# A change to a kernel

A Trainium2 kernel in Tile. Each change is traced through the code before it is run; then its result is given, and at the end why.

## The kernel

This version passes the check below.

~~~python
import heapq
from contextlib import ExitStack
import concourse.bass as bass
import concourse.tile as tile
from concourse import bass_isa, mybir
from concourse._compat import with_exitstack
from concourse.masks import make_identity
F32 = mybir.dt.float32
BF16 = mybir.dt.bfloat16
U32 = mybir.dt.uint32
AF = mybir.ActivationFunctionType
ALU = mybir.AluOpType
AX = mybir.AxisListType
P = 128
C = 256
NK = C // P
TOK = 4096
NT = TOK // P
CH = 4
NCHUNK = NT // CH
CW = CH * P
G = 32
GC = C // G
ROW = 64
CODES = 1024
CK = 32
HEADS = 4
DH = 32
URGENT = 3000
LAG1, LEN1 = 0.06, 0.6
LAGR = 0.03
LAG2 = 0.17
LAG3 = 0.06
@with_exitstack
def kernel_body(
    ctx: ExitStack,
    tc: tile.TileContext,
    x, xT, emb, emb_rows, wf, bf, wg, bg, wh, bh,
    w1, b1, w2, b2, w3, b3,
    w_qkv, w_out, b_out, gamma, beta,
    out,
):
    nc = tc.nc
    nb = x.shape[0]
    ctx.enter_context(nc.allow_non_contiguous_dma(reason="small weight vectors"))
    const = ctx.enter_context(tc.tile_pool(name="const", bufs=1))
    xa = ctx.enter_context(tc.tile_pool(name="xa", bufs=3))
    xm = ctx.enter_context(tc.tile_pool(name="xm", bufs=3))
    xb = ctx.enter_context(tc.tile_pool(name="xb", bufs=5))
    s1p = ctx.enter_context(tc.tile_pool(name="s1p", bufs=2))
    s2p = ctx.enter_context(tc.tile_pool(name="s2p", bufs=1))
    s3p = ctx.enter_context(tc.tile_pool(name="s3p", bufs=2))
    wts = ctx.enter_context(tc.tile_pool(name="wts", bufs=1))
    small = ctx.enter_context(tc.tile_pool(name="small", bufs=2))
    dram = ctx.enter_context(tc.tile_pool(name="dram", bufs=2, space=bass.MemoryType.DRAM))
    ps_m = ctx.enter_context(tc.tile_pool(name="ps_m", bufs=4, space=bass.MemoryType.PSUM))
    ps_w = ctx.enter_context(tc.tile_pool(name="ps_w", bufs=2, space=bass.MemoryType.PSUM))
    def bank(name):
        return ps_m.tile([P, 512], F32, tag="pm", name=name)
    def wide(name):
        return ps_w.tile([P, 1024], F32, tag="pw", name=name)
    ident = const.tile([P, P], F32, name="ident")
    make_identity(nc, ident)
    def blocks(name, size, value):
        t = const.tile([P, P], F32, name=name)
        nc.gpsimd.memset(t, value)
        v = t.rearrange("p (g c) -> p g c", c=size)
        n = P // size
        nc.gpsimd.affine_select(
            out=v, in_=v, compare_op=ALU.is_ge, fill=0.0, base=0,
            pattern=[[-size, n], [0, size]], channel_multiplier=1,
        )
        nc.gpsimd.affine_select(
            out=v, in_=v, compare_op=ALU.is_ge, fill=0.0, base=size - 1,
            pattern=[[size, n], [0, size]], channel_multiplier=-1,
        )
        return t
    gmat = blocks("gmat", GC, 1.0 / GC)
    ngmat = const.tile([P, P], F32, name="ngmat")
    nc.vector.tensor_scalar(ngmat, gmat, -1.0, None, ALU.mult)
    dmat = const.tile([P, P], F32, name="dmat")
    nc.vector.tensor_tensor(dmat, ident, gmat, ALU.subtract)
    hmask = blocks("hmask", DH, 1.0)
    neg_mat = s1p.tile([P, P], F32, tag="t4", name="neg_mat", bufs=5)
    nc.vector.memset(neg_mat, -1.0)
    neg32 = const.tile([P, 32], F32, name="neg32")
    nc.vector.memset(neg32, -1.0)
    half = const.tile([P, 1], F32, name="half")
    nc.vector.memset(half, 0.5)
    mhalf = const.tile([P, 4], F32, name="mhalf")
    nc.vector.memset(mhalf, -0.5)
    eps5 = const.tile([P, 1], F32, name="eps5")
    nc.vector.memset(eps5, 1e-5)
    PARTS = 3
    ones3 = const.tile([P, P], BF16, name="ones3")
    nc.gpsimd.memset(ones3, 0.0)
    nc.gpsimd.memset(ones3[0:PARTS, :], 1.0)
    below = const.tile([P, PARTS - 1], F32, name="below")
    nc.gpsimd.memset(below, 1.0)
    nc.gpsimd.affine_select(
        out=below, in_=below, compare_op=ALU.is_ge, fill=0.0, base=-1,
        pattern=[[-1, PARTS - 1]], channel_multiplier=1,
    )
    def row_tile(name):
        t = const.tile([P, 2, C], BF16, name=name)
        nc.gpsimd.memset(t, 0.0)
        return t
    h_row, qv_row, x_row = row_tile("h_row"), row_tile("qv_row"), row_tile("x_row")
    def put_row(dst, v, weight, tag, plus=None):
        v3 = small.tile([P, NK, PARTS], F32, tag="v3", name=f"v3_{tag}")
        nc.scalar.copy(v3, v.unsqueeze(2).to_broadcast([P, NK, PARTS]))
        pb = bank(f"prow_{tag}")
        weight(pb[:PARTS, :C], v3, plus)
        row = small.tile([PARTS, C], F32, tag="prow", name=f"row_{tag}", bufs=1)
        nc.scalar.copy(row, pb[:PARTS, :C])
        for n in range(PARTS - 1):
            top = small.tile([PARTS, C], BF16, tag="ptop", name=f"top_{tag}_{n}", bufs=1)
            nc.gpsimd.tensor_copy(top, row)
            off = small.tile([PARTS, C], F32, tag="poff", name=f"off_{tag}_{n}", bufs=1)
            nc.gpsimd.tensor_tensor(off, top, below[0:PARTS, n : n + 1].to_broadcast([PARTS, C]), ALU.mult)
            nc.gpsimd.tensor_tensor(row, row, off, ALU.subtract)
        nc.gpsimd.tensor_copy(dst[0:PARTS, :, :], row.unsqueeze(1).to_broadcast([PARTS, 2, C]))
    def by_weight(w):
        def make(out, v3, plus):
            for k in range(NK):
                nc.tensor.matmul(
                    out, lhsT=v3[:, k, :], rhs=w[:, k, :], start=(k == 0), stop=(plus is None and k == NK - 1),
                    skip_group_check=True,
                )
            for k in range(NK if plus is not None else 0):
                nc.tensor.matmul(
                    out[:, k * P : (k + 1) * P], lhsT=plus[:, k, :], rhs=ident, start=False, stop=(k == NK - 1),
                    skip_group_check=True,
                )
        return make
    def by_identity(out, v3, plus):
        for k in range(NK):
            nc.tensor.matmul(out[:, k * P : (k + 1) * P], lhsT=v3[:, k, :], rhs=ident, start=True, stop=True)
    e_raw = s2p.tile([P, NK, CODES], F32, tag="x0b", name="e_raw", bufs=2)
    nc.sync.dma_start(out=e_raw, in_=emb.rearrange("(k p) n -> p k n", p=P))
    e2 = const.tile([P, NK, CODES], F32, name="e2")
    nc.scalar.mul(e2, e_raw, 2.0)
    e_sq = s2p.tile([P, NK, CODES], F32, tag="x2b", name="e_sq", bufs=2)
    nc.vector.tensor_tensor(e_sq, e_raw, e_raw, ALU.mult)
    ne2 = const.tile([P, CODES], F32, name="ne2")
    for hf in range(2):
        pe = bank(f"pe_{hf}")
        for k in range(NK):
            nc.tensor.matmul(
                pe, lhsT=neg_mat, rhs=e_sq[:, k, hf * 512 : (hf + 1) * 512],
                start=(k == 0), stop=(k == NK - 1),
            )
        nc.scalar.copy(ne2[:, hf * 512 : (hf + 1) * 512], pe)
    def load_wfg(t):
        nc.sync.dma_start(out=t[:, :, 0:CK], in_=wf.rearrange("(k p) n -> p k n", p=P))
        nc.sync.dma_start(out=t[:, :, CK : 2 * CK], in_=wg.rearrange("(k p) n -> p k n", p=P))
    w_src = w_qkv.rearrange("(k p) (s n) -> p k s n", p=P, s=3)
    gam = s3p.tile([P, C], F32, tag="v2", name="gam", bufs=5)
    nc.scalar.dma_start(out=gam, in_=gamma.rearrange("(o n) -> o n", o=1).to_broadcast([P, C]))
    def centred(src, name):
        t = const.tile([P, 2, C], F32, name=name)
        nc.scalar.dma_start(out=t[:, 0, :], in_=src)
        m = small.tile([P, 1], F32, tag="cen", name=f"cen_{name}")
        nc.vector.tensor_reduce(m, t[:, 0, :], AX.X, ALU.add)
        nc.vector.tensor_scalar(m, m, -1.0 / C, None, ALU.mult)
        nc.vector.tensor_scalar(t[:, 0, :], t[:, 0, :], m, None, ALU.add)
        nc.vector.tensor_tensor(t[:, 1, :], t[:, 0, :], gam, ALU.mult)
        return t
    wo2 = centred(w_out, "wo2")
    bo2 = centred(b_out.rearrange("(o n) -> o n", o=1).to_broadcast([P, C]), "bo2")
    nc.vector.tensor_scalar(bo2, bo2, float(DH ** 0.5 / HEADS), None, ALU.mult)
    bfg = const.tile([P, 1], F32, name="bfg")
    for n, v in enumerate((bf, bf, bg, bg)):
        nc.scalar.dma_start(out=bfg[n * CK : (n + 1) * CK, :], in_=v.rearrange("(n o) -> n o", o=1))
    bh3 = const.tile([P, NK, PARTS], F32, name="bh3")
    for n in range(PARTS):
        nc.scalar.dma_start(out=bh3[:, :, n], in_=bh.rearrange("(k p) -> p k", p=P))
    one = const.tile([P, 1], F32, name="one")
    nc.vector.memset(one, 1.0)
    bet = const.tile([P, NK], F32, name="bet")
    nc.scalar.dma_start(out=bet, in_=beta.rearrange("(k p) -> p k", p=P))
    wrow_raw = const.tile([P, NK, 4], F32, name="wrow_raw")
    for n, w in enumerate((w1, w2, w3)):
        nc.scalar.dma_start(out=wrow_raw[:, :, n : n + 1], in_=w.rearrange("(k p o) -> p k o", p=P, o=1))
    wrow_n = const.tile([P, NK, P], F32, name="wrow_n")
    nc.vector.memset(wrow_n, 0.0)
    brow = const.tile([P, 1], F32, name="brow")
    nc.vector.memset(brow, 0.0)
    for n, bias in enumerate((b1, b2, b3)):
        for j in range(4):
            col = 32 * j + n
            nc.scalar.dma_start(out=brow[col : col + 1, :], in_=bias.rearrange("(n o) -> n o", o=1))
    attn = []
    for n in range(2):
        t = const.tile([P, CH, P], F32, name=f"attn_{n}")
        nc.vector.memset(t, 0.0)
        attn.append(t)
    m8s = []
    for n in range(4):
        t = const.tile([P, 8], F32, name=f"m8_{n}")
        nc.vector.memset(t, 3.0e38)
        m8s.append(t)
    def stats_tile(name):
        return small.tile([P, NK, NCHUNK, 6], F32, tag="gn_st", name=name, bufs=3)
    def chunk_stats(st, xt, ch):
        for k in range(NK):
            nc.vector.bn_stats(st[:, k, ch, :], xt[:, k, :])
    def gn_finish(st, kind, b):
        tag = f"{kind}_{b}"
        mv = small.tile([P, NK, 2], F32, tag="gn_mv", name=f"mv_{tag}")
        for k in range(NK):
            nc.vector.bn_aggr(mv[:, k, :], st[:, k, :, :].rearrange("p c s -> p (c s)"))
        mean = mv[:, :, 0]
        pg = bank(f"pg_{tag}")
        nc.tensor.matmul(pg[:, 0:NK], lhsT=dmat, rhs=mean, start=True, stop=True)
        nc.tensor.matmul(pg[:, NK : 2 * NK], lhsT=ngmat, rhs=mean, start=True, stop=True)
        d2 = small.tile([P, NK], F32, tag="gn_d", name=f"d_{tag}")
        nc.scalar.activation(d2, pg[:, 0:NK], AF.Square)
        pv = bank(f"pv_{tag}")
        nc.tensor.matmul(pv[:, 0:NK], lhsT=gmat, rhs=mv[:, :, 1], start=True, stop=False)
        nc.tensor.matmul(pv[:, 0:NK], lhsT=gmat, rhs=d2, start=False, stop=True)
        scale = small.tile([P, NK], F32, tag=f"gn_s{kind}", name=f"s_{tag}", bufs=3)
        nc.scalar.activation(scale, pv[:, 0:NK], AF.Identity, bias=eps5)
        nmean = small.tile([P, NK], F32, tag=f"gn_nm{kind}", name=f"nm_{tag}", bufs=3)
        nc.scalar.copy(nmean, pg[:, NK : 2 * NK])
        nc.gpsimd.tensor_tensor(scale, scale, mhalf[:, 0:NK], ALU.pow)
        nbias = small.tile([P, NK], F32, tag=f"gn_nb{kind}", name=f"nb_{tag}", bufs=3)
        nc.gpsimd.tensor_tensor(nbias, nmean, scale, ALU.mult)
        return scale, nmean, nbias
    def scaled(t, scale, engine):
        for k in range(NK):
            v = t[:, k]
            if engine is nc.scalar:
                nc.scalar.activation(v, v, AF.Copy, scale=scale[:, k : k + 1])
            else:
                engine.tensor_scalar(v, v, scale[:, k : k + 1], None, ALU.mult)
    norm0 = {}
    def stats0(b):
        tag = f"s0_{b}"
        st = stats_tile(f"st_{tag}")
        src = xT[b].rearrange("(k p) n -> p k n", p=P)
        for ch in range(NCHUNK):
            xt = xb.tile([P, NK, CW], F32, tag="xb", name=f"xs_{tag}_{ch}")
            nc.sync.dma_start(out=xt, in_=src[:, :, ch * CW : (ch + 1) * CW])
            chunk_stats(st, xt, ch)
            yield 1.5
        with tc.high_priority(offset=URGENT):
            norm0[b] = gn_finish(st, "n0", b)
        yield 2
    x1_d, norm1 = {}, {}
    def stage1(b):
        tag = f"s1_{b}"
        scale, _, nbias = norm0.pop(b)
        src = xT[b].rearrange("(k p) n -> p k n", p=P)
        tok = x[b].rearrange("(t p) c -> p t c", p=P)
        xt, xc, xn, nx2, pxt = {}, {}, {}, {}, {}
        def load(ch):
            xt[ch] = xa.tile([P, NK, CW], F32, tag="xa", name=f"xt_{tag}_{ch}")
            nc.sync.dma_start(out=xt[ch], in_=src[:, :, ch * CW : (ch + 1) * CW])
        def tokens(ch):
            xc[ch] = s1p.tile([P, CH, C], F32, tag="xc", name=f"xc_{tag}_{ch}")
            nc.sync.dma_start(out=xc[ch], in_=tok[:, ch * CH : (ch + 1) * CH, :])
        def norm(ch):
            xn[ch] = s1p.tile([P, NK, CW], F32, tag="xn", name=f"xn_{tag}_{ch}")
            sq = s1p.tile([P, NK, CW], F32, tag="t4", name=f"sq_{tag}_{ch}", bufs=5)
            for k in range(NK):
                nc.scalar.activation(
                    xn[ch][:, k, :], xt[ch][:, k, :], AF.Identity, bias=nbias[:, k : k + 1], scale=scale[:, k : k + 1]
                )
                nc.scalar.activation(
                    sq[:, k, :], xt[ch][:, k, :], AF.Square, bias=nbias[:, k : k + 1], scale=scale[:, k : k + 1]
                )
            px = bank(f"px_{tag}_{ch}")
            for t in range(CH):
                for k in range(NK):
                    nc.tensor.matmul(
                        px[32 * t : 32 * t + 32, :P], lhsT=neg32, rhs=sq[:, k, t * P : (t + 1) * P],
                        start=(k == 0), stop=(k == NK - 1),
                    )
            xrow = small.tile([P, P], F32, tag="xrow", name=f"xrow_{tag}_{ch}", bufs=1)
            nc.scalar.copy(xrow, px[:, :P])
            pxt[ch] = bank(f"pxt_{tag}_{ch}")
            nc.tensor.transpose(pxt[ch][:, :P], xrow, ident)
        def norm_rows(ch):
            px = pxt.pop(ch)
            nx2[ch] = small.tile([P, CH], F32, tag="x2", name=f"nx2_{tag}_{ch}")
            nc.vector.tensor_copy(nx2[ch], px[:, :P].rearrange("p (t n) -> p t n", n=32)[:, :, 0])
        st1 = stats_tile(f"st1_{tag}")
        x1_d[b] = []
        def back(ch):
            for k in range(NK):
                pt = bank(f"pt_{tag}_{ch}_{k}")
                for t in range(CH):
                    nc.tensor.transpose(
                        pt[:, t * P : (t + 1) * P], xc[ch][:, t, k * P : (k + 1) * P], ident
                    )
                nc.scalar.copy(xt[ch][:, k, :], pt)
            chunk_stats(st1, xt[ch], ch)
            d = dram.tile([P, NK, CW], F32, tag=f"x1_{ch}", name=f"x1_{tag}_{ch}")
            nc.sync.dma_start(out=d, in_=xt.pop(ch))
            x1_d[b].append(d)
        load(0)
        load(1)
        norm(0)
        norm_rows(0)
        tokens(0)
        yield 4
        for ch in range(NCHUNK):
            for t in range(CH):
                T = ch * CH + t
                nn = s1p.tile([P, CODES], F32, tag="t4", name=f"nn_{tag}_{T}", bufs=5)
                nc.scalar.activation(nn, ne2, AF.Identity, bias=nx2[ch][:, t : t + 1])
                pd = wide(f"pd_{tag}_{T}")
                for hf in range(2):
                    cols = slice(hf * 512, (hf + 1) * 512)
                    for k in range(NK):
                        nc.tensor.matmul(
                            pd[:, cols], lhsT=xn[ch][:, k, t * P : (t + 1) * P], rhs=e2[:, k, cols],
                            start=(k == 0), stop=(k == NK - 1),
                        )
                nd = s1p.tile([P, CODES], F32, tag="t4", name=f"nd_{tag}_{T}", bufs=5)
                m8 = m8s[T % 4]
                nc.vector.tensor_tensor_reduce(
                    out=nd, in0=pd, in1=nn, scale=1.0, scalar=-3.0e38, op0=ALU.add, op1=ALU.max,
                    accum_out=m8[:, 0:1],
                )
                i8 = small.tile([P, 8], U32, tag="i8", name=f"i8_{tag}_{T}", bufs=4)
                nc.vector.max_index(i8, m8, nd)
                nc.gpsimd.indirect_dma_start(
                    out=xc[ch][:, t, :], out_offset=None,
                    in_=emb_rows, in_offset=bass.IndirectOffsetOnAxis(ap=i8[:, 0:1], axis=0),
                    compute_op=ALU.add,
                )
                yield 4
                if t == 1:
                    if ch + 1 < NCHUNK:
                        norm(ch + 1)
                        yield 2
                if t == 2:
                    if ch + 1 < NCHUNK:
                        norm_rows(ch + 1)
                    if ch > 0:
                        back(ch - 1)
                        yield 2
                    if ch + 1 < NCHUNK:
                        tokens(ch + 1)
                    if ch + 2 < NCHUNK:
                        load(ch + 2)
        back(NCHUNK - 1)
        with tc.high_priority(offset=URGENT):
            norm1[b] = gn_finish(st1, "n1", b)
        yield 3
    x2_d, norm2 = {}, {}
    def layer1(b):
        tag = f"l1_{b}"
        scale, nmean, _ = norm1.pop(b)
        x1 = x1_d.pop(b)
        wfg_n = wts.tile([P, NK, 2 * CK], F32, tag="wfg_n", name=f"wfg_{tag}")
        load_wfg(wfg_n)
        wh_n = wts.tile([P, NK, C], F32, tag="wh_n", name=f"wh_{tag}")
        nc.sync.dma_start(out=wh_n, in_=wh.rearrange("(k p) n -> p k n", p=P))
        xt = {}
        def load(ch):
            xt[ch] = xm.tile([P, NK, CW], F32, tag="xm", name=f"xt_{tag}_{ch}")
            nc.sync.dma_start(out=xt[ch], in_=x1[ch])
        load(0)
        load(1)
        with tc.high_priority(offset=URGENT):
            scaled(wfg_n, scale, nc.scalar)
            scaled(wh_n, scale, nc.vector)
            pb = bank(f"pb_{tag}")
            for n in range(4):
                for k in range(NK):
                    nc.tensor.matmul(
                        pb[n * CK : (n + 1) * CK, 0:1], lhsT=wfg_n[:, k, (n // 2) * CK : (n // 2 + 1) * CK],
                        rhs=nmean[:, k : k + 1], start=(k == 0), stop=(k == NK - 1),
                    )
            bfg_n = small.tile([P, 1], F32, tag="bfg_n", name=f"bfg_{tag}")
            nc.scalar.activation(bfg_n, pb[:, 0:1], AF.Identity, bias=bfg)
            put_row(h_row, nmean, by_weight(wh_n), f"h_{tag}", plus=bh3)
        yield 5
        hs = {}
        st2 = stats_tile(f"st2_{tag}")
        def attend(ch):
            X = xt[ch]
            pfg = bank(f"pfg_{tag}_{ch}")
            HW = CW // 2
            for k in range(NK):
                for n in range(4):
                    nc.tensor.matmul(
                        pfg[n * CK : (n + 1) * CK, :HW], lhsT=wfg_n[:, k, (n // 2) * CK : (n // 2 + 1) * CK],
                        rhs=X[:, k, (n % 2) * HW : (n % 2 + 1) * HW], start=(k == 0), stop=(k == NK - 1),
                    )
            fg = s1p.tile([2 * CK, 2, HW], F32, tag="t4", name=f"fg_{tag}_{ch}", bufs=5)
            for n in range(2):
                part = slice(2 * n * CK, 2 * (n + 1) * CK)
                nc.scalar.activation(fg[:, n, :], pfg[part, :HW], AF.Identity, bias=bfg_n[part, :])
            ph = wide(f"ph_{tag}_{ch}").rearrange("p (t c) -> p t c", c=C)
            for t in range(CH):
                for k in range(NK):
                    nc.tensor.matmul(
                        ph[:, t, :], lhsT=X[:, k, t * P : (t + 1) * P], rhs=wh_n[:, k, :],
                        start=(t % 2 == 0 and k == 0), stop=False, skip_group_check=True,
                    )
                if t % 2 == 1:
                    nc.tensor.matmul(
                        ph[:, t - 1 : t + 1, :], lhsT=ones3, rhs=h_row, start=False, stop=True, skip_group_check=True
                    )
            hs[ch] = s1p.tile([P, CH, C], F32, tag="h", name=f"h_{tag}_{ch}")
            nc.scalar.copy(hs[ch], ph)
            at = attn[ch % 2]
            for n in range(2):
                psc = bank(f"psc_{tag}_{ch}_{n}").rearrange("p (t i) -> p t i", i=P)
                part = slice(n * CK, (n + 1) * CK)
                for t in range(2):
                    cols = slice(t * P, (t + 1) * P)
                    nc.tensor.matmul(psc[:, t, :], lhsT=fg[part, 1, cols], rhs=fg[part, 0, cols], start=True, stop=True)
                for r in range(2):
                    rows = slice(r * ROW, (r + 1) * ROW)
                    nc.scalar.activation(at[rows, 2 * n : 2 * n + 2, rows], psc[rows, 0:2, rows], AF.Tanh, scale=0.5)
            for r in range(2):
                rows = slice(r * ROW, (r + 1) * ROW)
                nc.scalar.activation(at[rows, :, rows], at[rows, :, rows], AF.Identity, scale=0.5, bias=half[rows, :])
        x2_d[b] = []
        def mix(ch):
            at = attn[ch % 2]
            po = wide(f"po_{tag}_{ch}").rearrange("p (k n) -> p k n", k=NK)
            for t in range(CH):
                for k in range(NK):
                    nc.tensor.matmul(
                        po[:, k, t * P : (t + 1) * P], lhsT=hs[ch][:, t, k * P : (k + 1) * P], rhs=at[:, t, :],
                        start=True, stop=True,
                    )
            nc.vector.tensor_tensor(xt[ch], po, xt[ch], ALU.add)
            chunk_stats(st2, xt[ch], ch)
            d = dram.tile([P, NK, CW], F32, tag=f"x2_{ch}", name=f"x2_{tag}_{ch}", bufs=4)
            nc.sync.dma_start(out=d, in_=xt[ch])
            x2_d[b].append(d)
            if ch + 2 < NCHUNK:
                load(ch + 2)
        attend(0)
        yield 6
        for ch in range(NCHUNK):
            if ch + 1 < NCHUNK:
                attend(ch + 1)
                yield 6
            mix(ch)
            yield 4
        with tc.high_priority(offset=URGENT):
            norm2[b] = gn_finish(st2, "n2", b)
        yield 2
    gates_d, rows_d = {}, {}
    def rows2(b):
        tag = f"r2_{b}"
        scale, nmean, _ = norm2[b]
        with tc.high_priority(offset=URGENT):
            pb = bank(f"pbr_{tag}")
            for k in range(NK):
                nc.scalar.activation(
                    wrow_n[:, k, :].rearrange("p (j n) -> p j n", n=32)[:, :, 0:3],
                    wrow_raw[:, k : k + 1, 0:3].to_broadcast([P, 4, 3]), AF.Copy, scale=scale[:, k : k + 1],
                )
            for k in range(NK):
                nc.tensor.matmul(
                    pb[:, 0:1], lhsT=wrow_n[:, k, :], rhs=nmean[:, k : k + 1], start=(k == 0), stop=(k == NK - 1)
                )
            brow_n = small.tile([P, 1], F32, tag="brow_n", name=f"brow_{tag}")
            nc.scalar.activation(brow_n, pb[:, 0:1], AF.Identity, bias=brow)
        x01 = small.tile([P, NT, 2], F32, tag="x01", name=f"x01_{tag}", bufs=3)
        rd = dram.tile([3, 2, 4, CW], F32, tag="rows", name=f"rows_{tag}", bufs=3)
        for h in range(2):
            pr = bank(f"pr_{tag}_{h}")
            for j in range(4):
                xt = xb.tile([P, NK, CW], F32, tag="xb", name=f"xr_{tag}_{h}_{j}")
                nc.sync.dma_start(out=xt, in_=x2_d[b][4 * h + j])
                part = slice(32 * j, 32 * j + 32)
                for k in range(NK):
                    nc.tensor.matmul(
                        pr[part, :], lhsT=wrow_n[:, k, part], rhs=xt[:, k, :], start=(k == 0), stop=(k == NK - 1)
                    )
            rows = s1p.tile([P, CW], F32, tag="t4", name=f"rows_{tag}_{h}", bufs=5)
            nc.scalar.activation(rows, pr, AF.Identity, bias=brow_n)
            for n in range(3):
                for j in range(4):
                    nc.sync.dma_start(out=rd[n : n + 1, h, j, :], in_=rows[32 * j + n : 32 * j + n + 1, :])
            pt = bank(f"prt_{tag}_{h}")
            for t in range(CH):
                nc.tensor.transpose(pt[:, t * P : (t + 1) * P], rows[:, t * P : (t + 1) * P], ident)
            nc.vector.tensor_copy(
                x01[:, 16 * h : 16 * h + 16, :].rearrange("p (j t) n -> p j t n", t=CH),
                pt.rearrange("p (t j n) -> p j t n", j=4, n=32)[:, :, :, 0:2],
            )
            yield 4
        rows_d[b] = x01, rd
    def stage2(b):
        tag = f"s2_{b}"
        HT = TOK // 2
        x01, rd = rows_d.pop(b)
        ext = small.tile([P, 2], F32, tag="ext", name=f"ext_{tag}", bufs=1)
        nc.vector.tensor_reduce(ext[:, 0:1], x01[:, :, 0], AX.X, ALU.max)
        nc.vector.tensor_reduce(ext[:, 1:2], x01[:, :, 0], AX.X, ALU.min, negate=True)
        ab = small.tile([P, 2], F32, tag="ab", name=f"ab_{tag}", bufs=1)
        nc.gpsimd.partition_all_reduce(ab, ext, P, bass_isa.ReduceOp.max)
        nmax = small.tile([P, NT], F32, tag="nmax", name=f"nmax_{tag}", bufs=1)
        nc.vector.tensor_scalar(nmax, x01[:, :, 1], ab[:, 0:1], -1.0, ALU.mult, ALU.mult)
        nc.vector.scalar_tensor_tensor(nmax, x01[:, :, 1], ab[:, 1:2], nmax, op0=ALU.mult, op1=ALU.min)
        den = small.tile([P, 2, NT], F32, tag="den", name=f"den_{tag}", bufs=1)
        num = small.tile([P, 2, NT], F32, tag="num", name=f"num_{tag}", bufs=1)
        halves = []
        for h in range(2):
            x0b = s2p.tile([P, HT], F32, tag="x0b", name=f"x0b_{tag}_{h}", bufs=2)
            x2b = s2p.tile([P, HT], F32, tag="x2b", name=f"x2b_{tag}_{h}", bufs=2)
            for dst, n in ((x0b, 0), (x2b, 2)):
                nc.sync.dma_start(
                    out=dst, in_=rd[n : n + 1, h, :, :].rearrange("o j n -> o (j n)").to_broadcast([P, HT])
                )
            halves.append((x0b, x2b))
        yield 2
        for h, (x0b, x2b) in enumerate(halves):
            for T in range(NT):
                ex = s2p.tile([P, HT], F32, tag="ex", name=f"ex_{tag}_{h}_{T}", bufs=2)
                nc.scalar.activation(
                    ex, x0b, AF.Exp, bias=nmax[:, T : T + 1], scale=x01[:, T, 1:2], accum_out=den[:, h, T : T + 1]
                )
                nc.vector.tensor_tensor_reduce(
                    out=ex, in0=ex, in1=x2b, scale=1.0, scalar=0.0, op0=ALU.mult, op1=ALU.add,
                    accum_out=num[:, h, T : T + 1],
                )
                yield 2.4
        gate = small.tile([P, NT], F32, tag="gate", name=f"gate_{tag}", bufs=1)
        nc.vector.tensor_tensor(gate, den[:, 0, :], den[:, 1, :], ALU.add)
        nc.vector.reciprocal(gate, gate)
        nsum = small.tile([P, NT], F32, tag="nsum", name=f"nsum_{tag}", bufs=1)
        nc.vector.tensor_tensor(nsum, num[:, 0, :], num[:, 1, :], ALU.add)
        nc.vector.tensor_tensor(gate, gate, nsum, ALU.mult)
        nc.scalar.activation(gate, gate, AF.Exp, scale=-1.0)
        nc.vector.tensor_scalar(gate, gate, 1.0, None, ALU.add)
        nc.vector.reciprocal(gate, gate)
        pg = bank(f"pgt_{tag}")
        nc.tensor.transpose(pg[:NT, :P], gate, ident)
        grow = small.tile([NT, P], F32, tag="grow", name=f"grow_{tag}")
        nc.vector.tensor_copy(grow, pg[:NT, :P])
        gd = dram.tile([NT, P], F32, tag="gate", name=f"gd_{tag}")
        nc.sync.dma_start(out=gd, in_=grow)
        gates_d[b] = gd
        yield 4
    def stage3(b):
        tag = f"s3_{b}"
        dst = out[b].rearrange("(t p) c -> p t c", p=P)
        scale, nmean, _ = norm2.pop(b)
        gd, x2 = gates_d.pop(b), x2_d.pop(b)
        st3 = stats_tile(f"st3_{tag}")
        x3 = []
        wk_n = wts.tile([P, NK, P], F32, tag="wk_n", name=f"wk_{tag}")
        nc.sync.dma_start(out=wk_n, in_=w_src[:, :, 1, :])
        wqv_n = wts.tile([P, NK, 2 * P], F32, tag="wqv_n", name=f"wqv_{tag}")
        nc.sync.dma_start(out=wqv_n[:, :, 0:P], in_=w_src[:, :, 0, :])
        nc.sync.dma_start(out=wqv_n[:, :, P:], in_=w_src[:, :, 2, :])
        xm = small.tile([P, NK], F32, tag="xm", name=f"xm_{tag}")
        nc.gpsimd.tensor_tensor(xm, bet, nmean, ALU.subtract)
        put_row(x_row, xm, by_identity, f"x_{tag}")
        for ch in range(NCHUNK):
            xt = xb.tile([P, NK, CW], F32, tag="xb", name=f"xg_{tag}_{ch}")
            nc.sync.dma_start(out=xt, in_=x2[ch])
            gb = s3p.tile([P, CW], F32, tag="gb", name=f"gb_{tag}_{ch}")
            nc.sync.dma_start(
                out=gb,
                in_=gd[ch * CH : (ch + 1) * CH, :].rearrange("t p -> (t p)").rearrange("(o n) -> o n", o=1)
                .to_broadcast([P, CW]),
            )
            u = s3p.tile([P, NK, CW], F32, tag="u4", name=f"u_{tag}_{ch}")
            for k in range(NK):
                nc.scalar.activation(u[:, k, :], gb, AF.Identity, bias=one, scale=scale[:, k : k + 1])
                nc.vector.scalar_tensor_tensor(
                    xt[:, k, :], xt[:, k, :], nmean[:, k : k + 1], u[:, k, :], op0=ALU.add, op1=ALU.mult
                )
            chunk_stats(st3, xt, ch)
            d = dram.tile([P, NK, CW], F32, tag=f"x3_{ch}", name=f"x3_{tag}_{ch}")
            nc.sync.dma_start(out=d, in_=xt)
            x3.append(d)
            yield 4
        with tc.high_priority(offset=URGENT):
            scale, nmean, _ = gn_finish(st3, "n3", b)
            scaled(wk_n, scale, nc.scalar)
            scaled(wqv_n, scale, nc.vector)
            put_row(qv_row, nmean, by_weight(wqv_n), f"qv_{tag}")
        yield 4
        nkm = small.tile([P, NCHUNK], F32, tag="nkm", name=f"nkm_{tag}")
        ks = small.tile([P, NCHUNK], F32, tag="ks", name=f"ks_{tag}")
        al = small.tile([P, NCHUNK], F32, tag="al", name=f"al_{tag}")
        ksum = small.tile([P, 1], F32, tag="ksum", name=f"ksum_{tag}")
        ctxa = wts.tile([P, P], F32, tag="ctxa", name=f"ctx_{tag}")
        qvs, qTs = {}, []
        def queries(ch):
            qv = qvs.pop(ch)
            pq = bank(f"pq_{tag}_{ch}")
            for t in range(CH):
                nc.tensor.transpose(pq[:, t * P : (t + 1) * P], qv[:, t, 0, :], ident)
            qT = s3p.tile([P, CW], F32, tag="v2", name=f"qT_{tag}_{ch}", bufs=5)
            nc.scalar.activation(qT, pq, AF.Copy, scale=float(DH ** -0.5))
            qd_ = dram.tile([P, CW], F32, tag=f"qT_{ch}", name=f"qd_{tag}_{ch}")
            nc.sync.dma_start(out=qd_, in_=qT)
            qTs.append(qd_)
        for ch in range(NCHUNK):
            xt = xb.tile([P, NK, CW], F32, tag="xb", name=f"xk_{tag}_{ch}")
            nc.sync.dma_start(out=xt, in_=x3[ch])
            pk = bank(f"pk_{tag}_{ch}")
            for k in range(NK):
                nc.tensor.matmul(pk, lhsT=wk_n[:, k, :], rhs=xt[:, k, :], start=(k == 0), stop=(k == NK - 1))
            now = nkm[:, ch : ch + 1]
            nc.vector.tensor_reduce(now, pk, AX.X, ALU.max, negate=True)
            if ch > 0:
                last = nkm[:, ch - 1 : ch]
                nc.gpsimd.tensor_scalar(now, now, last, None, ALU.min)
                nc.scalar.activation(al[:, ch : ch + 1], last, AF.Exp, scale=-1.0, bias=now)
            kx = s3p.tile([P, CW], F32, tag="v2", name=f"kx_{tag}_{ch}", bufs=5)
            nc.scalar.activation(kx, pk, AF.Exp, bias=now, accum_out=ks[:, ch : ch + 1])
            if ch > 0:
                nc.gpsimd.tensor_tensor(ksum, ksum, al[:, ch : ch + 1], ALU.mult)
                nc.gpsimd.tensor_tensor(ksum, ksum, ks[:, ch : ch + 1], ALU.add)
            else:
                nc.gpsimd.tensor_copy(ksum, ks[:, 0:1])
            qv = s3p.tile([P, CH, 2, P], F32, tag="u4", name=f"qv_{tag}_{ch}")
            qvs[ch] = qv
            for pr in range(CH // 2):
                pqv = bank(f"pqv_{tag}_{ch}_{pr}").rearrange("p (j n) -> p j n", j=2)
                for j in range(2):
                    t = 2 * pr + j
                    for k in range(NK):
                        nc.tensor.matmul(
                            pqv[:, j, :], lhsT=xt[:, k, t * P : (t + 1) * P], rhs=wqv_n[:, k, :],
                            start=(j == 0 and k == 0), stop=False, skip_group_check=True,
                        )
                nc.tensor.matmul(pqv, lhsT=ones3, rhs=qv_row, start=False, stop=True, skip_group_check=True)
                nc.scalar.copy(qv[:, 2 * pr : 2 * pr + 2, :, :].rearrange("p j s n -> p j (s n)"), pqv)
            pkt = bank(f"pkt_{tag}_{ch}")
            for t in range(CH):
                nc.tensor.transpose(pkt[:, t * P : (t + 1) * P], kx[:, t * P : (t + 1) * P], ident)
            ek = s3p.tile([P, CH, P], F32, tag="v2", name=f"ek_{tag}_{ch}", bufs=5)
            nc.scalar.copy(ek.rearrange("p t d -> p (t d)"), pkt)
            yield 5
            if ch > 0:
                queries(ch - 1)
            q4 = qv[:, :, 0, :].rearrange("p t (h d) -> p t h d", d=DH)
            qm = small.tile([P, CH, HEADS], F32, tag="qm", name=f"qm_{tag}_{ch}")
            nc.vector.tensor_reduce(qm, q4, AX.X, ALU.max)
            nc.gpsimd.tensor_tensor(q4, q4, qm.unsqueeze(3).to_broadcast([P, CH, HEADS, DH]), ALU.subtract)
            nc.scalar.activation(qv[:, :, 0, :], qv[:, :, 0, :], AF.Exp)
            qd = small.tile([P, CH, HEADS], F32, tag="qd", name=f"qd_{tag}_{ch}")
            nc.vector.tensor_reduce(qd, q4, AX.X, ALU.add)
            nc.vector.reciprocal(qd, qd)
            nc.gpsimd.tensor_tensor(q4, q4, qd.unsqueeze(3).to_broadcast([P, CH, HEADS, DH]), ALU.mult)
            pc = bank(f"pc_{tag}_{ch}")
            for t in range(CH):
                nc.tensor.matmul(pc[:, :P], lhsT=ek[:, t, :], rhs=qv[:, t, 1, :], start=(t == 0), stop=(t == CH - 1))
            if ch > 0:
                nc.vector.scalar_tensor_tensor(
                    ctxa, ctxa, al[:, ch : ch + 1], pc[:, :P], op0=ALU.mult, op1=ALU.add
                )
            else:
                nc.vector.tensor_copy(ctxa, pc[:, :P])
            yield 5
        queries(NCHUNK - 1)
        rk = small.tile([P, 1], F32, tag="rk", name=f"rk_{tag}")
        nc.vector.reciprocal(rk, ksum)
        with tc.high_priority(offset=URGENT):
            pt = bank(f"pct_{tag}")
            nc.tensor.transpose(pt[:, :P], ctxa, ident)
            ctx_bd = wts.tile([P, P], F32, tag="ctx_bd", name=f"ctxbd_{tag}")
            nc.vector.tensor_tensor(ctx_bd, pt[:, :P], hmask, ALU.mult)
            pw = bank(f"pw_{tag}")
            nc.tensor.matmul(pw, lhsT=ctx_bd, rhs=wo2, start=True, stop=True)
            wctx = wts.tile([P, 2, C], F32, tag="wctx", name=f"wctx_{tag}")
            nc.vector.scalar_tensor_tensor(
                wctx, pw.rearrange("p (s c) -> p s c", s=2), rk, bo2, op0=ALU.mult, op1=ALU.add
            )
        yield 4
        for ch in range(NCHUNK):
            xt = xb.tile([P, NK, CW], F32, tag="xb", name=f"xo_{tag}_{ch}")
            nc.sync.dma_start(out=xt, in_=x3[ch])
            qT = s3p.tile([P, CW], F32, tag="qo", name=f"qo_{tag}_{ch}")
            nc.sync.dma_start(out=qT, in_=qTs[ch])
            y = s3p.tile([P, CH, C], F32, tag="u4", name=f"y_{tag}_{ch}")
            for pr in range(2):
                ss = small.tile([P, 2], F32, tag="ln_ss", name=f"lss_{tag}_{ch}_{pr}")
                pos = []
                for j in range(2):
                    t = 2 * pr + j
                    po = bank(f"po_{tag}_{ch}_{t}").rearrange("p (s c) -> p s c", s=2)
                    nc.tensor.matmul(po, lhsT=qT[:, t * P : (t + 1) * P], rhs=wctx, start=True, stop=True)
                    nc.scalar.activation(po[:, 0, :], po[:, 0, :], AF.Square, accum_out=ss[:, j : j + 1])
                    pos.append(po)
                rs = small.tile([P, 2], F32, tag="ln_rs", name=f"lrs_{tag}_{ch}_{pr}")
                nc.gpsimd.tensor_scalar(rs, ss, 1.0 / C, 1e-3, ALU.mult, ALU.add)
                nc.gpsimd.tensor_tensor(rs, rs, mhalf[:, 0:2], ALU.pow)
                px = bank(f"pxo_{tag}_{ch}_{pr}").rearrange("p (j c) -> p j c", c=C)
                for j in range(2):
                    t = 2 * pr + j
                    for k in range(NK):
                        nc.tensor.matmul(
                            px[:, j, k * P : (k + 1) * P], lhsT=xt[:, k, t * P : (t + 1) * P], rhs=ident,
                            is_transpose=True, start=(j == 0 and k == 0), stop=False, skip_group_check=True,
                        )
                nc.tensor.matmul(px, lhsT=ones3, rhs=x_row, start=False, stop=True, skip_group_check=True)
                xs = s3p.tile([P, 2, C], F32, tag="v2", name=f"xs_{tag}_{ch}_{pr}", bufs=5)
                nc.scalar.copy(xs, px)
                for j in range(2):
                    t = 2 * pr + j
                    nc.vector.scalar_tensor_tensor(
                        y[:, t, :], pos[j][:, 1, :], rs[:, j : j + 1], xs[:, j, :], op0=ALU.mult, op1=ALU.add
                    )
                yield 3
            nc.sync.dma_start(out=dst[:, ch * CH : (ch + 1) * CH, :], in_=y)
    tasks, free = [], {}
    def task(stage, ready, length, gen, total):
        start = max(ready, free.get(stage, 0.0))
        free[stage] = start + length
        tasks.append((start, length, gen, total))
        return start + length
    for b in range(nb):
        left = nb - 1 - b
        if b > 0:
            tasks.append((b - 0.7, 0.5, stats0(b), 14))
        task("search", b, 1.0, stage1(b), 160)
        end = task("layer1", b + 1 + LAG1, LEN1 if left else 0.35, layer1(b), 90)
        task("rows", end + LAGR, 0.1, rows2(b), 8)
        end = task("exps", end + LAG2, 1.0 if left else 0.6, stage2(b), 160)
        task("layer3", end + LAG3, (0.5, 0.7)[left] if left < 2 else 1.0, stage3(b), 170)
    for _ in stats0(0):
        pass
    queue = [(start, n) for n, (start, _, _, _) in enumerate(tasks)]
    heapq.heapify(queue)
    while queue:
        now, n = heapq.heappop(queue)
        _, length, gen, total = tasks[n]
        step = next(gen, None)
        if step is not None:
            heapq.heappush(queue, (now + length * step / total, n))
def kernel(
    x, L0_conv_embeddings, L1_conv_Wf, L1_conv_bf, L1_conv_Wg, L1_conv_bg, L1_conv_Wh, L1_conv_bh,
    L2_conv_w1, L2_conv_b1, L2_conv_w2, L2_conv_b2, L2_conv_w3, L2_conv_b3,
    L3_conv_w_qkv, L3_conv_w_out, L3_conv_b_out, L3_conv_gamma, L3_conv_beta,
):
    import numpy as np
    import concourse.bacc as bacc
    from concourse.bass_utils import run_bass_kernel_spmd
    x = np.asarray(x)
    emb = np.asarray(L0_conv_embeddings)
    given = [
        ("x", x.reshape(x.shape[0], TOK, C)),
        ("xT", x.reshape(x.shape[0], TOK, C).transpose(0, 2, 1)),
        ("emb", emb),
        ("emb_rows", emb.T),
        ("wf", L1_conv_Wf), ("bf", L1_conv_bf), ("wg", L1_conv_Wg), ("bg", L1_conv_bg),
        ("wh", L1_conv_Wh), ("bh", L1_conv_bh),
        ("w1", L2_conv_w1), ("b1", L2_conv_b1), ("w2", L2_conv_w2), ("b2", L2_conv_b2),
        ("w3", L2_conv_w3), ("b3", L2_conv_b3),
        ("w_qkv", L3_conv_w_qkv), ("w_out", L3_conv_w_out), ("b_out", L3_conv_b_out),
        ("gamma", L3_conv_gamma), ("beta", L3_conv_beta),
    ]
    nc = bacc.Bacc("TRN2", target_bir_lowering=False, num_devices=1)
    arrays, args = {}, []
    for name, a in given:
        a = np.ascontiguousarray(a)
        arrays[f"in_{name}"] = a
        args.append(nc.dram_tensor(f"in_{name}", a.shape, mybir.dt.from_np(a.dtype), kind="ExternalInput").ap())
    o = nc.dram_tensor("out_0", (x.shape[0], TOK, C), F32, kind="ExternalOutput").ap()
    with tile.TileContext(nc) as tc:
        kernel_body(tc, *args, o)
    r = run_bass_kernel_spmd(nc, [arrays], core_ids=[0])
    return r.results[0]["out_0"].reshape(x.shape)
~~~

## The check

Each version is built for the chip and then run in the instruction-level simulator with its race detector on. The run must end, and the outputs must be finite and agree with the reference within bounds. A version can fail by a data race, a semaphore race, a deadlock, NaN or inf, wrong values, a read of memory that it has not written, or a refusal by the build. The simulator fills memory that was never written with NaN and refuses most reads of bytes that still belong to an earlier tile. Tile gives a tile its slot at its first write; tiles of one tag take their slots in the order in which the code first writes them, while other ready work may be reordered; a deadlock over slots is found when the kernel is built. The race detector takes semaphore waits and drains, with what follows from them, as order. Queue order serves between TensorE's matmuls and transposes, except in the row-tile case below; on another engine it does not order a compute instruction's write after an earlier compute instruction's read, whatever the distance. It also counts as data races, when nothing orders them, two engines on one PSUM bank and 32-partition quadrant, reads included; two matmuls from different row tiles of one tiling mode into one bank and quadrant; and two Pool instructions in which different Q7 cores both read or both write the same 16 partitions, the cores being counted from each operand's start partition. A wait on an engine's compute instruction covers its earlier compute instructions. Most reads of SBUF or PSUM bytes last written under another tensor's name are refused, padding included.

## Change 1, to the kernel above

~~~diff
--- before.py
+++ after.py
@@ -27,10 +27,11 @@
 HEADS = 4
 DH = 32
 URGENT = 3000
-LAG1, LEN1 = 0.06, 0.6
+LAG1, LEN1 = 0.06, 0.7
 LAGR = 0.03
 LAG2 = 0.17
-LAG3 = 0.06
+LAG3, LENG = 0.06, 0.8
+LAG4 = 0.04
 @with_exitstack
 def kernel_body(
     ctx: ExitStack,
@@ -155,7 +156,7 @@
         nc.sync.dma_start(out=t[:, :, 0:CK], in_=wf.rearrange("(k p) n -> p k n", p=P))
         nc.sync.dma_start(out=t[:, :, CK : 2 * CK], in_=wg.rearrange("(k p) n -> p k n", p=P))
     w_src = w_qkv.rearrange("(k p) (s n) -> p k s n", p=P, s=3)
-    gam = s3p.tile([P, C], F32, tag="v2", name="gam", bufs=5)
+    gam = s3p.tile([P, C], F32, tag="v2", name="gam", bufs=4)
     nc.scalar.dma_start(out=gam, in_=gamma.rearrange("(o n) -> o n", o=1).to_broadcast([P, C]))
     def centred(src, name):
         t = const.tile([P, 2, C], F32, name=name)
@@ -200,8 +201,8 @@
         t = const.tile([P, 8], F32, name=f"m8_{n}")
         nc.vector.memset(t, 3.0e38)
         m8s.append(t)
-    def stats_tile(name):
-        return small.tile([P, NK, NCHUNK, 6], F32, tag="gn_st", name=name, bufs=3)
+    def stats_tile(kind, name):
+        return small.tile([P, NK, NCHUNK, 6], F32, tag=f"gn_st{kind}", name=name, bufs=1)
     def chunk_stats(st, xt, ch):
         for k in range(NK):
             nc.vector.bn_stats(st[:, k, ch, :], xt[:, k, :])
@@ -237,7 +238,7 @@
     norm0 = {}
     def stats0(b):
         tag = f"s0_{b}"
-        st = stats_tile(f"st_{tag}")
+        st = stats_tile(0, f"st_{tag}")
         src = xT[b].rearrange("(k p) n -> p k n", p=P)
         for ch in range(NCHUNK):
             xt = xb.tile([P, NK, CW], F32, tag="xb", name=f"xs_{tag}_{ch}")
@@ -285,7 +286,7 @@
             px = pxt.pop(ch)
             nx2[ch] = small.tile([P, CH], F32, tag="x2", name=f"nx2_{tag}_{ch}")
             nc.vector.tensor_copy(nx2[ch], px[:, :P].rearrange("p (t n) -> p t n", n=32)[:, :, 0])
-        st1 = stats_tile(f"st1_{tag}")
+        st1 = stats_tile(1, f"st1_{tag}")
         x1_d[b] = []
         def back(ch):
             for k in range(NK):
@@ -380,7 +381,7 @@
             put_row(h_row, nmean, by_weight(wh_n), f"h_{tag}", plus=bh3)
         yield 5
         hs = {}
-        st2 = stats_tile(f"st2_{tag}")
+        st2 = stats_tile(2, f"st2_{tag}")
         def attend(ch):
             X = xt[ch]
             pfg = bank(f"pfg_{tag}_{ch}")
@@ -544,43 +545,51 @@
         nc.sync.dma_start(out=gd, in_=grow)
         gates_d[b] = gd
         yield 4
+    x3_d, norm3 = {}, {}
+    def gate2(b):
+        tag = f"g2_{b}"
+        scale, nmean, _ = norm2.pop(b)
+        gd, x2 = gates_d.pop(b), x2_d.pop(b)
+        st3 = stats_tile(3, f"st3_{tag}")
+        xm_ = small.tile([P, NK], F32, tag="xm", name=f"xm_{tag}")
+        nc.gpsimd.tensor_tensor(xm_, bet, nmean, ALU.subtract)
+        x3 = []
+        for ch in range(NCHUNK):
+            xt = xb.tile([P, NK, CW], F32, tag="xb", name=f"xg_{tag}_{ch}")
+            nc.sync.dma_start(out=xt, in_=x2[ch])
+            gb = s3p.tile([P, CW], F32, tag="gb", name=f"gb_{tag}_{ch}", bufs=1)
+            nc.sync.dma_start(
+                out=gb,
+                in_=gd[ch * CH : (ch + 1) * CH, :].rearrange("t p -> (t p)").rearrange("(o n) -> o n", o=1)
+                .to_broadcast([P, CW]),
+            )
+            for k in range(NK):
+                u = s3p.tile([P, CW], F32, tag="u2", name=f"u_{tag}_{ch}_{k}")
+                nc.scalar.activation(u, gb, AF.Identity, bias=one, scale=scale[:, k : k + 1])
+                nc.vector.scalar_tensor_tensor(
+                    xt[:, k, :], xt[:, k, :], nmean[:, k : k + 1], u, op0=ALU.add, op1=ALU.mult
+                )
+            chunk_stats(st3, xt, ch)
+            d = dram.tile([P, NK, CW], F32, tag=f"x3_{ch}", name=f"x3_{tag}_{ch}", bufs=3)
+            nc.sync.dma_start(out=d, in_=xt)
+            x3.append(d)
+            yield 4
+        with tc.high_priority(offset=URGENT):
+            scale, nmean, _ = gn_finish(st3, "n3", b)
+        x3_d[b], norm3[b] = x3, (scale, nmean, xm_)
+        yield 2
     def stage3(b):
         tag = f"s3_{b}"
         dst = out[b].rearrange("(t p) c -> p t c", p=P)
-        scale, nmean, _ = norm2.pop(b)
-        gd, x2 = gates_d.pop(b), x2_d.pop(b)
-        st3 = stats_tile(f"st3_{tag}")
-        x3 = []
+        x3 = x3_d.pop(b)
+        scale, nmean, xm_ = norm3.pop(b)
         wk_n = wts.tile([P, NK, P], F32, tag="wk_n", name=f"wk_{tag}")
         nc.sync.dma_start(out=wk_n, in_=w_src[:, :, 1, :])
         wqv_n = wts.tile([P, NK, 2 * P], F32, tag="wqv_n", name=f"wqv_{tag}")
         nc.sync.dma_start(out=wqv_n[:, :, 0:P], in_=w_src[:, :, 0, :])
         nc.sync.dma_start(out=wqv_n[:, :, P:], in_=w_src[:, :, 2, :])
-        xm = small.tile([P, NK], F32, tag="xm", name=f"xm_{tag}")
-        nc.gpsimd.tensor_tensor(xm, bet, nmean, ALU.subtract)
-        put_row(x_row, xm, by_identity, f"x_{tag}")
-        for ch in range(NCHUNK):
-            xt = xb.tile([P, NK, CW], F32, tag="xb", name=f"xg_{tag}_{ch}")
-            nc.sync.dma_start(out=xt, in_=x2[ch])
-            gb = s3p.tile([P, CW], F32, tag="gb", name=f"gb_{tag}_{ch}")
-            nc.sync.dma_start(
-                out=gb,
-                in_=gd[ch * CH : (ch + 1) * CH, :].rearrange("t p -> (t p)").rearrange("(o n) -> o n", o=1)
-                .to_broadcast([P, CW]),
-            )
-            u = s3p.tile([P, NK, CW], F32, tag="u4", name=f"u_{tag}_{ch}")
-            for k in range(NK):
-                nc.scalar.activation(u[:, k, :], gb, AF.Identity, bias=one, scale=scale[:, k : k + 1])
-                nc.vector.scalar_tensor_tensor(
-                    xt[:, k, :], xt[:, k, :], nmean[:, k : k + 1], u[:, k, :], op0=ALU.add, op1=ALU.mult
-                )
-            chunk_stats(st3, xt, ch)
-            d = dram.tile([P, NK, CW], F32, tag=f"x3_{ch}", name=f"x3_{tag}_{ch}")
-            nc.sync.dma_start(out=d, in_=xt)
-            x3.append(d)
-            yield 4
+        put_row(x_row, xm_, by_identity, f"x_{tag}")
         with tc.high_priority(offset=URGENT):
-            scale, nmean, _ = gn_finish(st3, "n3", b)
             scaled(wk_n, scale, nc.scalar)
             scaled(wqv_n, scale, nc.vector)
             put_row(qv_row, nmean, by_weight(wqv_n), f"qv_{tag}")
@@ -596,7 +605,7 @@
             pq = bank(f"pq_{tag}_{ch}")
             for t in range(CH):
                 nc.tensor.transpose(pq[:, t * P : (t + 1) * P], qv[:, t, 0, :], ident)
-            qT = s3p.tile([P, CW], F32, tag="v2", name=f"qT_{tag}_{ch}", bufs=5)
+            qT = s3p.tile([P, CW], F32, tag="v2", name=f"qT_{tag}_{ch}", bufs=4)
             nc.scalar.activation(qT, pq, AF.Copy, scale=float(DH ** -0.5))
             qd_ = dram.tile([P, CW], F32, tag=f"qT_{ch}", name=f"qd_{tag}_{ch}")
             nc.sync.dma_start(out=qd_, in_=qT)
@@ -613,7 +622,7 @@
                 last = nkm[:, ch - 1 : ch]
                 nc.gpsimd.tensor_scalar(now, now, last, None, ALU.min)
                 nc.scalar.activation(al[:, ch : ch + 1], last, AF.Exp, scale=-1.0, bias=now)
-            kx = s3p.tile([P, CW], F32, tag="v2", name=f"kx_{tag}_{ch}", bufs=5)
+            kx = s3p.tile([P, CW], F32, tag="v2", name=f"kx_{tag}_{ch}", bufs=4)
             nc.scalar.activation(kx, pk, AF.Exp, bias=now, accum_out=ks[:, ch : ch + 1])
             if ch > 0:
                 nc.gpsimd.tensor_tensor(ksum, ksum, al[:, ch : ch + 1], ALU.mult)
@@ -636,7 +645,7 @@
             pkt = bank(f"pkt_{tag}_{ch}")
             for t in range(CH):
                 nc.tensor.transpose(pkt[:, t * P : (t + 1) * P], kx[:, t * P : (t + 1) * P], ident)
-            ek = s3p.tile([P, CH, P], F32, tag="v2", name=f"ek_{tag}_{ch}", bufs=5)
+            ek = s3p.tile([P, CH, P], F32, tag="v2", name=f"ek_{tag}_{ch}", bufs=4)
             nc.scalar.copy(ek.rearrange("p t d -> p (t d)"), pkt)
             yield 5
             if ch > 0:
@@ -702,7 +711,7 @@
                             is_transpose=True, start=(j == 0 and k == 0), stop=False, skip_group_check=True,
                         )
                 nc.tensor.matmul(px, lhsT=ones3, rhs=x_row, start=False, stop=True, skip_group_check=True)
-                xs = s3p.tile([P, 2, C], F32, tag="v2", name=f"xs_{tag}_{ch}_{pr}", bufs=5)
+                xs = s3p.tile([P, 2, C], F32, tag="v2", name=f"xs_{tag}_{ch}_{pr}", bufs=4)
                 nc.scalar.copy(xs, px)
                 for j in range(2):
                     t = 2 * pr + j
@@ -722,10 +731,11 @@
         if b > 0:
             tasks.append((b - 0.7, 0.5, stats0(b), 14))
         task("search", b, 1.0, stage1(b), 160)
-        end = task("layer1", b + 1 + LAG1, LEN1 if left else 0.35, layer1(b), 90)
+        end = task("layer1", b + 1 + LAG1, LEN1 if left and b else 0.35, layer1(b), 90)
         task("rows", end + LAGR, 0.1, rows2(b), 8)
         end = task("exps", end + LAG2, 1.0 if left else 0.6, stage2(b), 160)
-        task("layer3", end + LAG3, (0.5, 0.7)[left] if left < 2 else 1.0, stage3(b), 170)
+        end = task("gate", end + LAG3, 0.15 if left < 2 else LENG, gate2(b), 36)
+        task("layer3", end + LAG4, (0.5, 0.7)[left] if left < 2 else 1.0, stage3(b), 140)
     for _ in stats0(0):
         pass
     queue = [(start, n) for n, (start, _, _, _) in enumerate(tasks)]
~~~

### Trace

1. The diff, hunk by hunk.
- Constants: `LEN1` 0.6 to 0.7, new `LENG = 0.8` and `LAG4 = 0.04`. They affect trace order only.
- `gam`, `qT`, `kx`, `ek`, `xs`: tag `v2` in `s3p` goes from 5 slots to 4.
- `stats_tile`: one tag `gn_st` with 3 slots becomes four tags `gn_st0..3` with 1 slot each.
- New generator `gate2`: takes the gating loop from `stage3`. `gb` has 1 slot, the new tag `u2` is [P, CW] with 2 slots, DRAM `x3_{ch}` has `bufs=3`, and `xm_` is written here.
- `stage3`: pops `x3_d` and `norm3`; `put_row(x_row, xm_, ...)` stays at its start.
- Schedule: `layer1(0)` has length 0.35, there is a new task "gate", and the `stage3` total is 140.

2. SBUF growth per partition. `v2` loses 2048 B and `gb` loses 2048 B. `u2` gains 2 × 2048 = 4096 B. A statistics tile is 2 × 8 × 6 × 4 = 384 B, and four slots replace three, so +384 B. `u4` stays at 4096 B because of `qv` and `y`. The net growth is 384 B, small enough to skip the full sum. PSUM is unchanged: 4 + 2 × 2 = 8 banks.

3. Schedule by hand. The batch count `nb` is not printed; the times below are for a batch far from the end.
- `layer1(0)` runs 1.06 to 1.41, `layer1(1)` 2.06 to 2.76. Its steps sum to 5 + 6 + 42 + 32 + 2 = 87 of 90, so `gn_finish` comes at b + 1.72.
- "rows" starts at end + 0.03, and "exps" at end + 0.17: 1.58 to 2.58 for b = 0, 2.93 to 3.93 for b = 1, then b + 1.93.
- "gate": b = 0 runs 2.64 to 3.44, and b ≥ 1 runs b + 2.99 to b + 3.79. The steps sum to 34 of 36; `norm3` is stored after 32, at start + 0.71.
- "layer3": b = 0 starts at 3.48, and b ≥ 1 at b + 3.83. The steps are 4 + 80 + 4 + 48 = 136 of 140, so each ends at start + 0.97, before the next starts.

4. Do the dictionary pops find their keys? `stage2` stores `gates_d[b]` after 2 + 64 × 2.4 = 155.6 of 160, inside its span, and `gate2` starts `LAG3` after that span. `stage3` starts `LAG4` after the span of `gate2`, which has stored `x3_d` and `norm3` at 32/36. `rows2` reads `norm2[b]` at about b + 1.8, well before `norm2.pop(b)`. With `left < 2` the same chaining through `end` holds. Every key is present.

5. Can a one-slot statistics tag deadlock? Each tag belongs to one stage. `st` of batch b is last read by `bn_aggr` in that stage's `gn_finish`. `free[stage]` makes the next batch's stage start after the span ends, and `stats0(b)` spans b − 0.7 to b − 0.2. So each release precedes the next first write in trace order. All `NCHUNK` entries are written by `chunk_stats` before `bn_aggr` reads them.

6. Tag `xm` in `small`, 2 slots, now held from `gate2(b)` to the copy in `put_row`. It is written at b + 2.99 and read at b + 3.83. The next is written at b + 3.99. For b = 0 it is written at 2.64 and read at 3.48. Near the end, batch nb−2 starts its gate at about b + 2.99, after `stage3(nb−3)` has started at (b − 1) + 3.83 = b + 2.83. Batch nb−1 starts its gate at about nb + 1.39, while `stage3(nb−2)` is queued behind `free["layer3"]`, about nb + 1.83. That makes two tiles live, which fits two slots.

7. Tags `gn_sn3`, `gn_nmn3`, `gn_nbn3`, 3 slots each. At most batches nb−3 (already read at the start of its stage), nb−2 and nb−1 are live. For `n2`: written at b + 1.72, last read at b + 3.61. The tile of b + 2 is written at b + 3.72 and that of b + 3 at b + 4.72. Three slots hold this. With `layer1` of the last batch at 0.35, the tile of nb−1 is written near nb + 0.39, when nb−3 lives until nb + 0.61: live are nb−3, nb−2 and nb−1, exactly three, since nb−4 was released at nb − 0.39.

8. DRAM tags.
- `x2_{ch}` (`bufs=4`) lives from b + 1.19 to b + 3.61, so at most 3 or 4 batches are live. The write for b + 4 at b + 5.19 comes after the release of b.
- `gate` (`bufs=2`): written at b + 2.9, read until b + 3.61; the tile of b + 2 is written later.
- `x3_{ch}` (`bufs=3`): written from b + 2.99, read until b + 4.8; the tile of b + 3 comes at b + 5.99. At the tail, nb−3 lives until nb + 1.8, while nb−2 is written at nb + 0.99 and nb−1 at nb + 1.39. That is three live tiles.
- `x01` (3 slots, but in `small`, in SBUF) lives from b + 1.8 to b + 2.9, and `rows` is last read in the first step of `stage2`, at b + 1.93.

9. Is `v2` with 4 slots enough? `gam` is released after the `centred` calls. In the key loop `kx` is read by transposes and released. `ek` stays across `yield 5` until the `pc` matmuls, and `qT` is written meanwhile, so at most 3 tiles overlap. In the output loop `xs` is read in the same step. Only `stage3` uses the tag and its batches do not overlap in trace order.

10. `gb` with one slot and `u2`. `gb` of chunk ch is written by DMA and read by two ScalarE activations; the DMA of ch + 1 waits for that release, and those readers come earlier in trace order. `u` is written whole by `nc.scalar.activation(u, gb, ...)` and then read as in1 beside `xt[:, k, :]`; both are [128, 512] SBUF starting at partition 0, which is legal for VectorE. Slots alternate with k = 0, 1. Tile puts semaphores on each reuse.

11. Do interleaved stages hold shared slots across yields? `gate2` finishes with its `xb` tile, by the store to `d`, before `yield 4`. `stage3` holds one `xb` tile across a `yield 3` in the output loop and releases it in the key loop before yielding; the pool has 5 slots. For `pm` (4 slots), `pxt` is held from `norm` to `norm_rows`, one bank. The output step holds `pos[0]`, `pos[1]` and `px`, three banks, and 3 + 1 = 4 fits. `gn_finish` needs two. `u4` is now used only by `stage3`, with two live `qv` tiles in two slots.

12. Shared constant rows. `x_row` is written at the start of `stage3(b)`, after the output loop of b − 1 has been traced (start + 0.97), so those reads are ordered first. `qv_row` is the same. `h_row` and `wrow_n` are rewritten one batch apart, after their readers: `layer1` ends at b + 1.74 and the next starts at b + 2.06. The value `bet − nmean` uses the `n2` mean, taken before `scale, nmean` are rebound, so the arithmetic is unchanged.

13. Weighing. No pop misses, no tag needs more slots than it has, and the arithmetic is the same. The riskiest new item is the tail count of `xm`, which fills its slots exactly; the read of `xm_` at the start of `stage3` closes it. What remains possible is a slot cycle from the scheduler's reordering with `high_priority`, or SBUF lacking 384 B. The forecast is a pass.

Verdict before the run: it passes the check (chance of passing: 80 in 100).

### Result

The version passed the check. It also gave the right result on a Trainium2 chip.

## Why change 1 passed

A near version deadlocked:

~~~text
DeadlockException: Deadlock detected!
Tile wk_s3_2_11020 (needed by I-11021, InstDMACopy from kernel.py::587) is waiting for a slot of tag 'wk_n' of pool 'wts' (bufs=1); all of that tag's slots are held by wk_s3_1_8369.
Tile wqv_s3_2_11022 (needed by I-11023, InstDMACopy from kernel.py::589) is waiting for a slot of tag 'wqv_n' of pool 'wts' (bufs=1); all of that tag's slots are held by wqv_s3_1_8371.
Tile st_s0_5_7215 (needed by I-7218, InstBNStats from kernel.py::208) is waiting for a slot of tag 'gn_st' of pool 'small' (bufs=3); all of that tag's slots are held by st1_s1_4_6406, st2_l1_3_6650, st3_g2_1_6355.
[cut]
~~~

From that version to this one:

~~~diff
--- before.py
+++ after.py
@@ -202,6 +202,6 @@
         nc.vector.memset(t, 3.0e38)
         m8s.append(t)
-    def stats_tile(name):
-        return small.tile([P, NK, NCHUNK, 6], F32, tag="gn_st", name=name, bufs=3)
+    def stats_tile(kind, name):
+        return small.tile([P, NK, NCHUNK, 6], F32, tag=f"gn_st{kind}", name=name, bufs=1)
     def chunk_stats(st, xt, ch):
         for k in range(NK):
@@ -239,5 +239,5 @@
     def stats0(b):
         tag = f"s0_{b}"
-        st = stats_tile(f"st_{tag}")
+        st = stats_tile(0, f"st_{tag}")
         src = xT[b].rearrange("(k p) n -> p k n", p=P)
         for ch in range(NCHUNK):
@@ -287,5 +287,5 @@
             nx2[ch] = small.tile([P, CH], F32, tag="x2", name=f"nx2_{tag}_{ch}")
             nc.vector.tensor_copy(nx2[ch], px[:, :P].rearrange("p (t n) -> p t n", n=32)[:, :, 0])
-        st1 = stats_tile(f"st1_{tag}")
+        st1 = stats_tile(1, f"st1_{tag}")
         x1_d[b] = []
         def back(ch):
@@ -382,5 +382,5 @@
         yield 5
         hs = {}
-        st2 = stats_tile(f"st2_{tag}")
+        st2 = stats_tile(2, f"st2_{tag}")
         def attend(ch):
             X = xt[ch]
@@ -551,5 +551,5 @@
         scale, nmean, _ = norm2.pop(b)
         gd, x2 = gates_d.pop(b), x2_d.pop(b)
-        st3 = stats_tile(f"st3_{tag}")
+        st3 = stats_tile(3, f"st3_{tag}")
         xm_ = small.tile([P, NK], F32, tag="xm", name=f"xm_{tag}")
         nc.gpsimd.tensor_tensor(xm_, bet, nmean, ALU.subtract)
~~~

The weak place was the statistics tiles. Moving the gating loop into `gate2` and spreading it over `LENG = 0.8` makes `st3` live for most of a period, from its first `bn_stats` to the `bn_aggr` in `gn_finish`. In the original, `st3` took only 32 of the 170 steps of `stage3`, about 0.19, so three shared slots were enough.

For a middle batch, four tiles are then live together. Between times 4.3 and 4.7, `stage1(4)` holds `st1` (first `back(0)` near 4.2), `layer1(3)` holds `st2` (first written in `mix(0)` near 4.19, last read at 4.72), `gate2(1)` holds `st3` (3.99 to 4.70), and `stats0(5)` starts at 4.3.

The near version's message shows exactly this: `st_s0_5_7215` waits for tag `gn_st` (bufs=3), held by `st1_s1_4_6406`, `st2_l1_3_6650` and `st3_g2_1_6355`. The message is cut before the rest of the cycle, but the code shows how it can close: the `xb` tiles that `stats0(5)` loads are released only by the waiting `bn_stats`, so they fill the five `xb` slots before the last chunks of `gate2(1)` are loaded and `st3` is never finished, while the `gn_finish` calls that release `st2` and `st1` write their `gn_mv` tiles after that of `gate2(1)` in code order; the `wk_n` and `wqv_n` waits likely follow from that stall. The build found the cycle, so no program existed.

The deciding rule comes from the code and the message: a tag with fewer slots than tiles live at once in trace order can deadlock, and does when the release of the tiles that hold its slots depends, through other tiles or the tag order, on the waiting write. The line `tag=f"gn_st{kind}", name=name, bufs=1` gives each stage its own slot, and within a stage each `bn_aggr` is traced before the next batch's first write.

The trace in hindsight. Step 5 decided it: one tag per stage, each release before the next write. It did not count the four tiles that a shared tag would have had to hold.

Step 3: "`gn_finish` comes at b + 1.72", repeated in step 7. It runs after 85 of 90 steps: 1.06 + 0.7 × 85/90 = 1.72 holds. Step 6: "about nb + 1.83" is the queued start of `stage3(nb−2)`; `stage3(nb−3)` starts at nb + 0.83 with length 1.0, so nb + 1.83 holds as well. A time in steps 6 and 8 is false. Steps 6 and 8 start the gate of batch nb−1 at "nb + 1.39". Its "exps" task waits for `free["exps"]` until nb + 0.93 and lasts 0.6, so the gate starts at nb + 1.59. That is still before nb + 1.8, so the counts of two `xm` tiles and three `x3_{ch}` tiles stand.

Steps 3 and 6 to 8 rested on the unprinted `nb`; the message shows batch 5 exists. The pass settles the doubts on 384 B of SBUF and on slot cycles.

To carry over. When a stage is split off or stretched in an interleaved schedule, count on the timeline how many tiles of each shared tag are live at once, above all tiles held across many yields such as statistics accumulators, and compare that count with `bufs`.
